# A change to a kernel

A Trainium2 kernel in raw Bass. Each change is traced through the code before it is run; then its result is given, and at the end why.

## The inputs

From the reference program:

~~~python
kernel_name = 'mk_xattn_ffn_d2_seqx_r8_9ae9b9'
~~~

The reference program's inputs, by name, type and shape:

~~~text
x: float32 [8, 128, 128]
ctx_1024: float32 [8, 128, 128]
mask_1x1xSxS2_bk1: bool [1, 1, 128, 128]
L0_xattn_Wq: float32 [128, 128]
L0_xattn_bq: float32 [128]
L0_xattn_Wk: float32 [128, 128]
L0_xattn_bk: float32 [128]
L0_xattn_Wv: float32 [128, 128]
L0_xattn_bv: float32 [128]
L0_xattn_Wo: float32 [128, 128]
L0_xattn_bo: float32 [128]
L0_xattn_rpe_table: float32 [32, 16]
L0_ffn_U1: float32 [128, 32]
L0_ffn_V1: float32 [32, 512]
L0_ffn_b1: float32 [512]
L0_ffn_U2: float32 [512, 32]
L0_ffn_V2: float32 [32, 128]
L0_ffn_b2: float32 [128]
L1_xattn_Wq: float32 [16, 128, 8]
L1_xattn_bq: float32 [16, 8]
L1_xattn_Wk: float32 [16, 128, 8]
L1_xattn_bk: float32 [16, 8]
L1_xattn_Wv: float32 [16, 128, 8]
L1_xattn_bv: float32 [16, 8]
L1_xattn_Wo: float32 [128, 128]
L1_xattn_bo: float32 [128]
L1_ffn_gate_w: float32 [16, 128]
L1_ffn_w_gate: float32 [16, 128, 64]
L1_ffn_w_up: float32 [16, 128, 64]
L1_ffn_w_down: float32 [16, 64, 128]
L1_ffn_sw_gate: float32 [128, 64]
L1_ffn_sw_up: float32 [128, 64]
L1_ffn_sw_down: float32 [64, 128]
~~~

## The kernel

This version passes the check below. Parts that the changes do not touch are left out, as marked.

~~~python
from contextlib import ExitStack
import numpy as np
import concourse.bass as bass
from concourse import mybir
F32 = mybir.dt.float32
BF16 = mybir.dt.bfloat16
U8 = mybir.dt.uint8
ACT = mybir.ActivationFunctionType
ALU = mybir.AluOpType
AX = mybir.AxisListType
BATCH, SEQ, D = 8, 128, 128
HEADS, DK = 16, 8
HALF = HEADS // 2
PAIRS = BATCH // 2
TOK = 2 * SEQ
FF, RANK = 512, 32
FCH = FF // 128
EXPERTS, HID, TOPK = 16, 64, 8
# ... lines 19 to 25 stand in the diff
Q_PART = (0, 0, 0, 1, 1, 2)
K_PART = (0, 1, 2, 0, 1, 0)
PRODS = len(Q_PART)
HROWS = PRODS * DK
SROWS = 2 * HROWS
QROWS = SROWS + 3
VW = 32
def bass_xattn_ffn_moe(nc, x_d, ctx_d, mask_d, wqk_d, wv_d, wo_d, bqk_d, bv_d, rows_d, table_d, u1t_d, v1_d, b1_d,
                       u2t_d, v2_d, gate_d, wg_d, wu_d, wd_d, swd_d, ident_d, onehot_d, expsel_d, out_d):
    rel_d = nc.dram_tensor("rel_bias_scratch", (HEADS, REL + 1), F32, kind="Internal").ap()
    with ExitStack() as ctx:
        def sb(name, shape, dt=F32):
            return ctx.enter_context(nc.sbuf_tensor(name, shape, dt))
        sems = {}
        def sem(name):
            if name not in sems:
                sems[name] = ctx.enter_context(nc.semaphore(name))
            return sems[name]
        def after(eng, name, p, n=None, of=1):
            n = of if n is None else n
            v = p * of + n
            if not (isinstance(v, int) and v <= 0):
                eng.wait_ge(sem(name), v)
        def before(eng, name, p, of=1):
            if not (isinstance(p, int) and p == 0):
# ... lines 51 to 68 stand in the diff
            if isinstance(turn, str):
                return [u for u in BODY[ring] if u in LATE]
            skip = LATE if isinstance(turn, int) and turn == 0 else FRONT if isinstance(turn, int) and turn == PAIRS - 1 else []
            return [u for u in BODY[ring] if u not in skip]
        def number(ring, name, turn):
            k, body = len(BANKS[ring]), BODY[ring]
            assert len(body) % k == 0
            n = uses(ring, turn).index(name)
            if isinstance(turn, str) and turn == "setup":
                return n % k, n // k
            if isinstance(turn, int) and turn == 0:
                n += len(SETUP[ring])
                return n % k, n // k
            n += len(SETUP[ring]) + len(uses(ring, 0))
            if isinstance(turn, str):
                n += len(body) * (PAIRS - 2) + len(uses(ring, PAIRS - 1))
                return n % k, n // k
            return n % k, turn * (len(body) // k) + (n // k - len(body) // k)
        def fill(pe, ring, name, turn):
            k, n = number(ring, name, turn)
            if not (isinstance(n, int) and n == 0):
                pe.wait_ge(sem(f"{ring}_free{k}"), n)
            return BANKS[ring][k]
        def filled(ins, ring, name, turn):
            ins.then_inc(sem(f"{ring}_full{number(ring, name, turn)[0]}"), 1)
        def read(eng, ring, name, turn):
            k, n = number(ring, name, turn)
            eng.wait_ge(sem(f"{ring}_full{k}"), n + 1)
            return BANKS[ring][k]
        def free(ins, ring, name, turn):
            ins.then_inc(sem(f"{ring}_free{number(ring, name, turn)[0]}"), 1)
        def freed(eng, ring, name, turn):
            k, n = number(ring, name, turn)
            eng.wait_ge(sem(f"{ring}_free{k}"), n + 1)
        wqk = sb("wqk", [128, 2, 2, D])
        wv = sb("wv", [128, 2, D])
        wo = sb("wo", [128, 2, D])
        bqk = sb("bqk", [128, 4])
        bqs = sb("bqs", [128, 2])
        bvb = sb("bvb", [128, 2, 2 * D])
        rowb = sb("rowb", [128, 3, 2, D])
        table = sb("table", [BUCKETS, HEADS])
        onehot = sb("onehot", [BUCKETS, REL + 1])
        u1t = sb("u1t", [RANK, D])
        v1 = sb("v1", [RANK, FF])
# ... lines 114 to 116 left out
        w1 = sb("w1", [128, FF])
        w2 = sb("w2", [128, FCH, D])
# ... lines 119 to 121 left out
        gateT = sb("gateT", [128, EXPERTS])
# ... lines 123 to 126 left out
        ident = sb("ident", [128, 128])
        identb = sb("identb", [128, 128], BF16)
# ... lines 129 to 138 stand in the diff
        res = [sb(f"res{n}", [128, 2, D]) for n in range(4)]
        xs = [None] + [sb(f"x{n}", [128, 2, D]) for n in range(1, 4)]
# ... lines 141 to 143 left out
        xcT = sb("xcT_sb", [128, 2, TOK])
# ... lines 145 to 149 left out
        qf = sb("qf", [128, 2, TOK])
        qr = sb("qr", [128, 2, TOK])
        qsp = sb("qsp", [128, 3, 2, TOK], BF16)
        kf = sb("kf", [128, 2, TOK])
        kr = sb("kr", [128, 2, TOK])
        ksp = sb("ksp", [128, 3, 2, TOK], BF16)
        qz = [sb(f"qz{l}", [QROWS, HALF, 2, TOK], BF16) for l in range(2)]
# ... lines 157 to 170 stand in the diff
        ct3 = sb("ct3", [128, 2, 2, SEQ])
        fv = sb("fv", [128, FCH, TOK])
# ... lines 173 to 192 left out
        combT = sb("combT_sb", [3 * EXPERTS, TOK], BF16)
# ... lines 194 to 199 left out
        def _(sp):
            def load_pair(p):
                sp.dma_start(x0[:], x_d[bass.ds(2 * p, 2)].rearrange("b s d -> s b d")).then_inc(sem("x0_in"), 16)
                sp.dma_start(cx[:], ctx_d[bass.ds(2 * p, 2)].rearrange("b s d -> s b d")).then_inc(sem("cx_in"), 16)
            def stack_q(l, p):
                after(sp, f"q_split{l}", p)
                for n, part in enumerate(Q_PART):
                    for hh in range(2):
                        r = 2 * DK * n + DK * hh
                        sp.dma_start(qz[l][r:r + DK, :, hh, :],
                                     qsp[64 * hh:64 * hh + 64, part, l, :]).then_inc(sem(f"qz{l}_in"), 16)
            def stack_k(l, p):
# ... lines 212 to 221 stand in the diff
            sp.dma_start(wv[:], wv_d).then_inc(sem("proj_in"), 16)
            sp.dma_start(bqk[:], bqk_d).then_inc(sem("bqk_in"), 16)
            sp.dma_start(table[:], table_d).then_inc(sem("rel_in"), 16)
            sp.dma_start(onehot[:], onehot_d).then_inc(sem("rel_in"), 16)
            sp.dma_start(mask8[:], mask_d).then_inc(sem("mask_in"), 16)
            sp.dma_start(u1t[:], u1t_d).then_inc(sem("ffw_in"), 16)
            sp.dma_start(v1[:], v1_d).then_inc(sem("ffw_in"), 16)
# ... lines 229 to 231 left out
            sp.dma_start(bvb[:], bv_d.partition_broadcast(128)).then_inc(sem("bias_in"), 16)
            sp.dma_start(rowb[:], rows_d.partition_broadcast(128)).then_inc(sem("bias_in"), 16)
# ... lines 234 to 244 stand in the diff
            stack_k(0, 0)
            stack_q(0, 0)
# ... lines 247 to 254 left out
            def store(p, first):
                after(sp, "xout", p, of=2)
                sp.dma_start(out_d[bass.ds(first, 2)].rearrange("b s d -> s b d"), xout[:]).then_inc(sem("stored"), 16)
            def body(i):
                first = isinstance(i, int) and i == 0
                last = isinstance(i, int) and i == PAIRS - 1
# ... lines 261 to 276 stand in the diff
                if not first:
                    store(i - 1, out_row)
            after(sp, "res0", 0)
            body(0)
# ... lines 281 to 288 stand in the diff
        def _(pool):
            def power(n, p):
                after(pool, f"ve{n}", p)
                pool.tensor_tensor(rstd[:, n, :], ve[:, n, :], half[:, 0:2], ALU.pow).then_inc(sem(f"rstd{n}"), 1)
            def residual(n, src):
                pool.tensor_tensor(res[n][:], src[:], rowb[:, n], ALU.add).then_inc(sem(f"res{n}"), 1)
            def split_q(l, p, turn):
                freed(pool, "m", f"q{l}", turn)
                pool.tensor_tensor(qr[:, l], qf[:, l], qsp[:, 0, l], ALU.subtract).then_inc(sem(f"q_rest{l}"), 1)
                after(pool, f"q_mid{l}", p)
# ... lines 299 to 305 stand in the diff
                after(pool, f"k_mid{l}", p)
# ... lines 307 to 313 stand in the diff
                                   vf[:].rearrange("p (b l h d) -> p b l h d", b=2, l=2, d=DK)[:, :, l],
                                   bvb[:].rearrange("p b (l h d) -> p b l h d", l=2, d=DK)[:, :, l],
                                   ALU.add).then_inc(sem(f"va{l}"), 1)
# ... lines 317 to 324 left out
            split_k(0, 0, "setup")
            split_q(0, 0, "setup")
            split_k(1, 0, "setup")
            pool.wait_ge(sem("bias_in"), 32)
            after(pool, "x0_in", 0, of=16)
# ... lines 330 to 339 stand in the diff
                p = i - 1
                if not last:
# ... lines 342 to 350 left out
                if not last:
# ... lines 352 to 364 left out
        def _(act):
            def copy_turned(dst, name, turn):
                src = read(act, "m", name, turn)
                free(act.activation(dst, src[:, 0:TOK], ACT.Copy), "m", name, turn)
            def copy_front(turn):
                src = read(act, "m", "xcT", turn)
                free(act.activation(xcT[:], src[:], ACT.Copy), "m", "xcT", turn)
# ... lines 372 to 409 stand in the diff
                    f = 2 * n + k
                    ins = act.activation(fv[:, f], src[:, k * TOK:(k + 1) * TOK], ACT.Identity, bias=b1[:, f:f + 1])
                free(ins, "m", f"ff{n}", i)
                freed(act, "m", f"ff{n}", i)
                act.activation(fs[:, 2 * n:2 * n + 2], fv[:, 2 * n:2 * n + 2], ACT.Square, scale=GELU_A ** 0.5)\
                   .then_inc(sem("fsq"), 1)
            def gelu_tanh(n, i):
                after(act, "fw", i, n + 1, 2)
                act.activation(fs[:, 2 * n:2 * n + 2], fw[:, 2 * n:2 * n + 2], ACT.Tanh, scale=GELU_C)\
                   .then_inc(sem("ftanh"), 1)
            def router_squares(p):
                after(act, "xn3", p, of=2)
                for b in range(2):
                    act.activation(sq[:, b], xn[3][:, b], ACT.Square, accum_out=ss[:, b:b + 1]).then_inc(sem("ss"), 1)
            def router_tanh(p, turn):
                freed(act, "m", "logit", turn)
                act.activation(th[:], lg[:], ACT.Tanh, scale=0.5).then_inc(sem("th"), 1)
            def copy_comb(turn):
                src = read(act, "m", "combT", turn)
                v = src[:].bitcast(BF16)[0:3 * EXPERTS, 0:TOK]
                free(act.activation(combT[:], v, ACT.Copy), "m", "combT", turn)
            def gate_tanh(c, p, turn):
                if c >= 2:
                    after(act, "ga", p, c - 1, ECH + 1)
                if c < ECH:
                    src, rows = read(act, "s", f"gu{c}", turn), 128
                else:
# ... lines 437 to 444 stand in the diff
            copy_front("setup")
            project_k(0, "setup")
            project_q(0, 0, "setup")
            middle_k(0, 0)
            middle_q(0, 0)
            top_k1(0, "setup")
# ... lines 451 to 484 stand in the diff
                if not last:
                    copy_v(i + 1, i)
# ... lines 487 to 489 left out
                copy_turned(xnT[1][:], "xn1T", i)
                if not last:
# ... lines 492 to 497 left out
                if not last:
# ... lines 499 to 504 left out
                copy_turned(xnT[2][:], "xn2T", i)
# ... lines 506 to 513 left out
            with act.Fori(1, PAIRS - 1) as i:
                body(i)
# ... lines 516 to 523 stand in the diff
            gate_tanh(1, p, "tail")
            router_tanh(p, "tail")
            copy_comb("tail")
            for c in range(2, ECH + 1):
                gate_tanh(c, p, "tail")
        @block.vector
        def _(dve):
            def variance(n, src, p):
                for b in range(2):
                    dve.bn_stats(stats[:, n, b], src[:, b]).then_inc(sem(f"stats{n}"), 1)
                after(dve, f"stats{n}", p, of=2)
# ... lines 535 to 537 left out
                after(dve, f"mv{n}", p, of=2)
                dve.tensor_scalar(ve[:, n], mv[:, n, :, 1], LN_EPS, None, ALU.add).then_inc(sem(f"ve{n}"), 1)
            def normalize(n, src, p):
                after(dve, f"rstd{n}", p)
# ... lines 542 to 579 stand in the diff
                    free(dve.transpose(ct1[:, b], src[:]), "m", f"C{l}{b}", turn)
                for b in range(2):
                    freed(dve, "m", f"C{l}{b}", turn)
                    dve.reciprocal(crc[:, b], ct1[:, b, :, :, DK]).then_inc(sem(f"crc{l}"), 1)
                for b in range(2):
                    after(dve, f"crc{l}", p, b + 1, 2)
                    dve.tensor_tensor(ct2[:, b].rearrange("p q g d -> p g q d"), ct1[:, b, :, :, 0:DK],
                                      crc[:, b].unsqueeze(3).broadcast_to([128, 4, 4, DK]), ALU.mult)\
# ... lines 588 to 591 left out
            def add_residual(l, p, turn):
                n = 1 if l == 0 else 3
                src = read(dve, "m", f"o{l}", turn)
                after(dve, f"res{n - 1}", p)
                free(dve.tensor_tensor(xs[n][:], src[:, 0:TOK].rearrange("p (b d) -> p b d", b=2), res[n - 1][:],
                                       ALU.add), "m", f"o{l}", turn)
                freed(dve, "m", f"o{l}", turn)
            def gelu_argument(n, i):
                after(dve, "fsq", i, n + 1, 2)
                h = slice(2 * n, 2 * n + 2)
                dve.scalar_tensor_tensor(fw[:, h], fs[:, h], 1.0, fv[:, h], ALU.add, ALU.mult).then_inc(sem("fw"), 1)
            def gelu_output(n, i):
                after(dve, "ftanh", i, n + 1, 2)
                h = slice(2 * n, 2 * n + 2)
                dve.scalar_tensor_tensor(fh[:, h], fs[:, h], 1.0, fv[:, h], ALU.add, ALU.mult).then_inc(sem("fh"), 1)
# ... lines 607 to 632 left out
            def router_weights(p):
                after(dve, "sel", p)
                after(dve, "th", p)
                dve.scalar_tensor_tensor(sw[:], th[:], 1.0, sel[:], ALU.add, ALU.mult).then_inc(sem("sw"), 1)
                after(dve, "sw", p)
                dve.tensor_reduce(sws[:], sw[:], AX.X, ALU.add).then_inc(sem("sws"), 1)
# ... lines 639 to 647 left out
                dve.tensor_tensor(cr[:], comb[:], csp[:, :, 0], ALU.subtract).then_inc(sem("cr"), 1)
# ... lines 649 to 651 left out
                dve.tensor_tensor(csp[:, :, 2], cr[:], csp[:, :, 1], ALU.subtract).then_inc(sem("csp"), 1)
# ... lines 653 to 669 left out
            def output(p):
                dve.wait_ge(sem("stored"), 16 * (p + 1))
                after(dve, "down", p, of=ECH + 1)
                for b in range(2):
                    dve.tensor_tensor(xout[:, b], Y_BANK[:, b * D:(b + 1) * D], xs[3][:, b], ALU.add)\
                       .then_inc(sem("xout"), 1)
            dve.memset(nmw[:], 0.0).then_inc(sem("pads"), 1)
            dve.memset(cspw[:], 0.0).then_inc(sem("pads"), 1)
            dve.wait_ge(sem("half"), 1)
            after(dve, "x0_in", 0, of=16)
            variance(0, x0, 0)
            normalize(0, x0, 0)
            for l in range(2):
                dve.memset(qz[l][:], 0.0).then_inc(sem("stacks_cleared"), 1)
                dve.memset(kst[l][64:QROWS], 1.0).then_inc(sem("kst_ones"), 1)
# ... lines 685 to 688 left out
            dve.tensor_copy(identb[:], ident[:]).then_inc(sem("identb"), 1)
            dve.wait_ge(sem("gsq"), 1)
            dve.tensor_scalar(gss[:, 0:1], gss[:, 0:1], L2_EPS * L2_EPS, None, ALU.max).then_inc(sem("gss"), 1)
# ... lines 692 to 728 stand in the diff
                    variance(3, xs[3], p)
# ... lines 730 to 759 left out
            with dve.Fori(1, PAIRS - 1) as i:
# ... lines 761 to 768 stand in the diff
            normalize(3, xs[3], p)
            router_clamp(p)
            router_best(p, "tail")
            router_weights(p)
            for c in range(ECH + 1):
                hidden(c, p, "tail")
            output(p)
        @block.tensor
        def _(pe):
            def turn_tokens(n, name, i, turn):
                after(pe, f"xn{n}", i, of=2)
                dst = fill(pe, "m", name, turn)
                for b in range(2):
                    ins = pe.transpose(dst[:, b * SEQ:(b + 1) * SEQ], xn[n][:, b], ident[:])
                filled(ins, "m", name, turn)
            def turn_front(p, turn):
                after(pe, "xn0", p, of=2)
                after(pe, "cx_in", p, of=16)
                dst = fill(pe, "m", "xcT", turn)
                for k, src in enumerate((xn[0], cx)):
                    for b in range(2):
                        t = (2 * k + b) * SEQ
                        ins = pe.transpose(dst[:, t:t + SEQ], src[:, b], ident[:])
# ... lines 792 to 812 stand in the diff
                    after(pe, f"qz{l}_in", p, of=2 * PRODS * 16)
                for c in cs:
                    dst = fill(pe, "s", f"S{l}{b}{c}", turn)
                    for s in range(4):
                        hp, hh = (4 * c + s) // 2, (4 * c + s) % 2
                        tok = slice(b * SEQ, (b + 1) * SEQ)
# ... lines 819 to 850 stand in the diff
                dst = fill(pe, "m", f"C{l}{b}", turn)
                for c in range(4):
                    freed(pe, "t", f"T{l}{b}{c}", turn)
                    for s in range(4 * c, 4 * c + 4):
                        head = HALF * (s % 2) + s // 2
                        j, g = head // 4, head % 4
                        ins = pe.matmul(dst[32 * j:32 * j + VW, g * SEQ:(g + 1) * SEQ], va[:, l, b, head],
                                        pt[:, l, b, s], start=True, stop=True)
                filled(ins, "m", f"C{l}{b}", turn)
            def attention_out(l, p, turn):
                after(pe, f"ct3{l}", p, of=2)
                dst = fill(pe, "m", f"o{l}", turn)
                for b in range(2):
                    ins = pe.matmul(dst[:, b * D:(b + 1) * D], ct3[:, l, b], wo[:, l], start=True, stop=True)
                filled(ins, "m", f"o{l}", turn)
            def ffn_up(n, i):
                if n == 0:
                    freed(pe, "m", "xn1T", i)
                dst = fill(pe, "m", f"ff{n}", i)
# ... lines 870 to 908 left out
            def down(c, p, turn):
                rows = 128 if c < ECH else HID
                freed(pe, *(("t", f"cb{c}") if c < ECH else ("m", "shared")), turn)
                for b in range(2):
                    ins = pe.matmul(Y_BANK[:, b * D:(b + 1) * D], hT[0:rows, c % 2, b * SEQ:(b + 1) * SEQ],
                                    wd[:, c] if c < ECH else swd[:], start=(c == 0 and b == 0), stop=(c == ECH),
                                    skip_group_check=True)
# ... lines 916 to 923 left out
            dst = fill(pe, "m", "w1", "setup")
            filled(pe.matmul(dst[:], u1t[:], v1[:], start=True, stop=True), "m", "w1", "setup")
            dst = fill(pe, "m", "w2", "setup")
            for n in range(FCH):
                ins = pe.matmul(dst[:, n * D:(n + 1) * D], u2t[:, n * 128:(n + 1) * 128], v2[:], start=True, stop=True)
            filled(ins, "m", "w2", "setup")
            pe.wait_ge(sem("rel_in"), 32)
            dst = fill(pe, "m", "rel0", "setup")
# ... lines 932 to 940 stand in the diff
            turn_front(0, "setup")
            pe.wait_ge(sem("proj_in"), 32)
            keys("setup")
            queries(0, "setup")
            value_rows("setup")
            pe.wait_ge(sem("identb"), 1)
            pe.wait_ge(sem("wo_in"), 16)
            pe.wait_ge(sem("kst_ones"), 2)
            def body(i):
                p = i - 1
# ... lines 951 to 986 stand in the diff
                values(0, 1, i, i)
                if not first:
                    turn_tokens(3, "xn3T", p, i)
                    logits(i)
                if not last:
                    value_rows(i)
                attention_out(0, i, i)
                if not first:
                    gate_up(0, i)
                    gate_up(1, i)
                turn_tokens(1, "xn1T", i, i)
# ... lines 998 to 1009 left out
                turn_tokens(2, "xn2T", i, i)
# ... lines 1011 to 1019 left out
            body(PAIRS - 1)
# ... lines 1021 to 1032 stand in the diff
            logits("tail")
            gate_up(0, "tail")
            gate_up(1, "tail")
            turn_weights(p, "tail")
            spread(0, "tail")
            spread(1, "tail")
            for c in range(ECH + 1):
                chunk(c, p, "tail")
def bucket_onehot():
    behind = np.maximum(np.arange(REL) - (SEQ - 1), 0)
# ... lines 1043 to 1047 left out
    out = np.zeros((BUCKETS, REL + 1), np.float32)
    out[bucket, np.arange(REL)] = 1.0
# ... lines 1050 to 1053 left out
        first = e * HID
# ... lines 1055 to 1099 left out
~~~

## The check

Each version is built for the chip and then run in the instruction-level simulator with its race detector on. The run must end, and the outputs must be finite and agree with the reference within bounds. A version can fail by a data race, a semaphore race, a deadlock, NaN or inf, wrong values, a read of memory that it has not written, or a refusal by the build. The simulator fills memory that was never written with NaN and refuses most reads of bytes that still belong to an earlier tile.

## Change 1, to the kernel above

~~~diff
--- before.py
+++ after.py
@@ -19,7 +19,7 @@
 ECH = EXPERTS * HID // 128
 BUCKETS, MAX_DISTANCE = 32, 512
 REL = 2 * SEQ - 1
-NEG = -float(2 ** 100)
+MASKED = float(2 ** 100)
 LN_EPS, L2_EPS = 1e-5, 1e-12
 GELU_C, GELU_A = 0.7978845608028654, 0.044715
 SCALE = float(DK) ** -0.5
@@ -51,18 +51,18 @@
                 eng.wait_ge(sem(name), p * of)
         bank = [ctx.enter_context(nc.psum_tensor(f"bank{i}", [128, 512], F32)) for i in range(8)]
         Y_BANK = bank[7]
-        FRONT = ["xcT", "k", "q0", "v"]
+        FRONT = ["xcT", "k0", "k1", "q0", "v0", "v1"]
         LATE = (["xn3T", "logit", "combT", "shared", "C10", "C11", "nmT10", "nmT11", "o1"]
                 + [f"{n}{c}" for n in ("gu", "cb") for c in range(ECH)]
                 + [f"{n}1{b}{c}" for n in "ST" for b in range(2) for c in range(4)])
         BODY = {
-            "m": ["nmT00", "xcT", "nmT10", "k", "q0", "nmT11", "C10", "nmT01", "C11", "C00", "o1", "C01",
-                  "xn3T", "logit", "v", "o0", "xn1T", "ff0", "ff1", "combT", "ffy", "xn2T", "q1", "shared"],
+            "m": ["xcT", "nmT10", "k0", "k1", "q0", "nmT11", "C10", "C11", "C00", "o1", "C01", "xn3T",
+                  "logit", "v0", "v1", "o0", "xn1T", "ff0", "ff1", "combT", "ffy", "xn2T", "q1", "shared"],
             "s": [f"S{lb}{c}" for lb in ("00", "10", "11", "01") for c in range(4)] + [f"gu{c}" for c in range(ECH)],
             "t": [f"T{lb}{c}" for lb in ("00", "10", "11", "01") for c in range(4)] + [f"cb{c}" for c in range(ECH)],
         }
         BANKS = {"m": bank[4:7], "s": bank[0:2], "t": bank[2:4]}
-        SETUP = {"m": ["w1", "w2", "rel0", "maskT", "gateT"] + FRONT, "s": [], "t": []}
+        SETUP = {"m": ["w1", "w2", "rel0", "gateT"] + FRONT, "s": [], "t": []}
         def uses(ring, turn):
             if isinstance(turn, str) and turn == "setup":
                 return SETUP[ring]
@@ -129,10 +129,8 @@
         expsel = sb("expsel", [3 * EXPERTS, ECH, 128], BF16)
         mask8 = sb("mask8", [SEQ, SEQ], U8)
         maskn = sb("maskn", [SEQ, SEQ])
-        masknT = sb("masknT", [SEQ, SEQ])
         relrow = sb("relrow", [HEADS, REL + 1])
         biasq = sb("biasq", [SEQ, HALF, 2, SEQ])
-        biaskp = sb("biaskp", [SEQ, 3, HALF, 2, SEQ], BF16)
         half = sb("half", [128, 4])
         x0 = sb("x0", [128, 2, D])
         cx = sb("cx", [128, 2, D])
@@ -157,14 +155,13 @@
         kst = [sb(f"kst{l}", [QROWS, HALF, TOK], BF16) for l in range(2)]
         vf = sb("vf", [128, 2 * TOK])
         va = sb("va", [128, 2, 2, HEADS, VW])
-        es = sb("es", [128, 2, 512])
+        es = sb("es", [128, 2, HEADS, SEQ])
         mx = sb("mx", [128, 2, 2, HEADS])
-        mr = sb("mr", [128, 2, 2, HEADS])
-        nmw = sb("nm", [128, 2, 2, 128], BF16)
-        nm = nmw[:, :, :, 0:3 * HEADS].rearrange("p l b (n h) -> p l b n h", n=3)
-        nmT = sb("nmT_sb", [3 * HEADS, 2, 2, SEQ], BF16)
+        mr = sb("mr", [128, 2, HEADS])
+        nmw = sb("nm", [128, 2, 128], BF16)
+        nm = nmw[:, :, 0:3 * HEADS].rearrange("p b (n h) -> p b n h", n=3)
+        nmT = sb("nmT_sb", [3 * HEADS, 2, SEQ], BF16)
         pt = sb("pt", [128, 2, 2, HEADS, SEQ])
-        biask = pt[:, 1, 0].rearrange("p (a b) q -> p a b q", b=2)
         ct1 = sb("ct1", [128, 2, 4, 4, 32])
         crc = sb("crc", [128, 2, 4, 4])
         ct2 = sb("ct2", [128, 2, 4, 4, DK])
@@ -212,10 +209,10 @@
                 for n, part in enumerate(K_PART):
                     r = 2 * DK * n
                     sp.dma_start(kst[l][r:r + 2 * DK, :, :], ksp[:, part, l, :]).then_inc(sem(f"kst{l}_in"), 16)
-            def max_rows(l, b, turn):
-                freed(sp, "m", f"nmT{l}{b}", turn)
-                sp.dma_start(qz[l][SROWS:QROWS, :, :, b * SEQ:(b + 1) * SEQ],
-                             nmT[:, l, b, :]).then_inc(sem(f"max{l}{b}_in"), 16)
+            def max_rows(b, turn):
+                freed(sp, "m", f"nmT1{b}", turn)
+                sp.dma_start(qz[1][SROWS:QROWS, :, :, b * SEQ:(b + 1) * SEQ],
+                             nmT[:, b, :]).then_inc(sem(f"max1{b}_in"), 16)
             sp.dma_start(ident[:], ident_d).then_inc(sem("ident_in"), 16)
             load_pair(0)
             sp.dma_start(wqk[:], wqk_d).then_inc(sem("proj_in"), 16)
@@ -234,11 +231,10 @@
             freed(sp, "m", "rel0", "setup")
             sp.dma_start(rel_d, relrow[:]).then_inc(sem("stored"), 16)
             sp.wait_ge(sem("stored"), 16)
-            for tile in (biasq, biask):
-                for hh in range(2):
-                    src = bass.AP(tensor=rel_d.tensor, offset=HALF * hh * (REL + 1),
-                                  ap=[[1, SEQ], [REL + 1, HALF], [1, SEQ]])
-                    sp.dma_start(tile[:, :, hh, :], src).then_inc(sem("biasqk_in"), 16)
+            for hh in range(2):
+                src = bass.AP(tensor=rel_d.tensor, offset=HALF * hh * (REL + 1),
+                              ap=[[1, SEQ], [REL + 1, HALF], [1, SEQ]])
+                sp.dma_start(biasq[:, :, hh, :], src).then_inc(sem("biasq_in"), 16)
             sp.wait_ge(sem("stacks_cleared"), 2)
             sp.wait_ge(sem("kst_ones"), 2)
             after(sp, "k_split0", 0)
@@ -261,16 +257,13 @@
                 out_row = 2 * (i - 1) if isinstance(i, int) else sp.snap(2 * i - 2)
                 if not last:
                     load_pair(i + 1)
-                max_rows(0, 0, i)
-                if not first:
-                    max_rows(1, 0, i)
-                    max_rows(1, 1, i)
-                max_rows(0, 1, i)
-                if not first:
+                if not first:
+                    max_rows(0, i)
+                    max_rows(1, i)
                     read(sp, "t", "T113", i)
                 stack_k(1, i)
                 if not last:
-                    read(sp, "t", "T013", i)
+                    after(sp, "k_split0", i + 1)
                     stack_k(0, i + 1)
                     stack_q(0, i + 1)
                 stack_q(1, i)
@@ -281,8 +274,8 @@
             with sp.Fori(1, PAIRS - 1) as i:
                 body(i)
             body(PAIRS - 1)
-            max_rows(1, 0, "tail")
-            max_rows(1, 1, "tail")
+            max_rows(0, "tail")
+            max_rows(1, "tail")
             store(PAIRS - 1, 2 * (PAIRS - 1))
             sp.wait_ge(sem("stored"), 16 * (PAIRS + 1))
         @block.gpsimd
@@ -299,7 +292,7 @@
                 pool.tensor_tensor(qsp[:, 2, l], qr[:, l], qsp[:, 1, l], ALU.subtract).then_inc(sem(f"q_split{l}"), 1)
             def split_k(l, p, turn):
                 if l == 0:
-                    freed(pool, "m", "k", turn)
+                    freed(pool, "m", "k0", turn)
                 else:
                     after(pool, "k_top1", p)
                 pool.tensor_tensor(kr[:, l], kf[:, l], ksp[:, 0, l], ALU.subtract).then_inc(sem(f"k_rest{l}"), 1)
@@ -307,7 +300,7 @@
                 pool.tensor_tensor(ksp[:, 2, l], kr[:, l], ksp[:, 1, l], ALU.subtract).then_inc(sem(f"k_split{l}"), 1)
             def add_value_bias(l, p, turn):
                 if l == 0:
-                    freed(pool, "m", "v", turn)
+                    freed(pool, "m", "v1", turn)
                 elif not (isinstance(turn, int) and turn == 0):
                     read(pool, "m", "C11", turn)
                 pool.tensor_tensor(va[:, l, :, :, 0:DK],
@@ -330,10 +323,6 @@
             residual(0, x0)
             pool.wait_ge(sem("va_cleared"), 1)
             add_value_bias(0, 0, "setup")
-            for n in range(2):
-                pool.wait_ge(sem("bias_part"), n + 1)
-                dst = biask if n == 0 else biaskp[:, 2]
-                pool.tensor_tensor(dst[:], biask[:], biaskp[:, n], ALU.subtract).then_inc(sem("bias_rest"), 1)
             def body(i):
                 first = isinstance(i, int) and i == 0
                 last = isinstance(i, int) and i == PAIRS - 1
@@ -372,38 +361,56 @@
             def project_q(l, p, turn):
                 src = read(act, "m", f"q{l}", turn)[:, 0:TOK]
                 before(act, f"qz{l}_in", p, of=2 * PRODS * 16)
-                act.activation(qf[:, l], src, ACT.Identity, bias=bqs[:, l:l + 1], scale=SCALE)
-                free(act.activation(qsp[:, 0, l], src, ACT.Identity, bias=bqs[:, l:l + 1], scale=SCALE),
+                scale = SCALE if l else -SCALE
+                act.activation(qf[:, l], src, ACT.Identity, bias=bqs[:, l:l + 1], scale=scale)
+                free(act.activation(qsp[:, 0, l], src, ACT.Identity, bias=bqs[:, l:l + 1], scale=scale),
                      "m", f"q{l}", turn)
             def middle_q(l, p):
                 after(act, f"q_rest{l}", p)
                 act.activation(qsp[:, 1, l], qr[:, l], ACT.Copy).then_inc(sem(f"q_mid{l}"), 1)
             def project_k(p, turn):
-                src = read(act, "m", "k", turn)
+                bias = lambda l: bqk[:, 2 * l + 1:2 * l + 2]
+                src = read(act, "m", "k0", turn)
                 before(act, "kst0_in", p, of=PRODS * 16)
-                bias = lambda l: bqk[:, 2 * l + 1:2 * l + 2]
                 act.activation(kf[:, 0], src[:, 0:TOK], ACT.Identity, bias=bias(0))
-                act.activation(ksp[:, 0, 0], src[:, 0:TOK], ACT.Identity, bias=bias(0))
-                free(act.activation(kf[:, 1], src[:, TOK:2 * TOK], ACT.Identity, bias=bias(1)), "m", "k", turn)
+                free(act.activation(ksp[:, 0, 0], src[:, 0:TOK], ACT.Identity, bias=bias(0)), "m", "k0", turn)
+                src = read(act, "m", "k1", turn)
+                free(act.activation(kf[:, 1], src[:, 0:TOK], ACT.Identity, bias=bias(1)), "m", "k1", turn)
             def top_k1(p, turn):
                 before(act, "kst1_in", p, of=PRODS * 16)
-                freed(act, "m", "k", turn)
+                freed(act, "m", "k1", turn)
                 act.activation(ksp[:, 0, 1], kf[:, 1], ACT.Copy).then_inc(sem("k_top1"), 1)
             def middle_k(l, p):
                 after(act, f"k_rest{l}", p)
                 act.activation(ksp[:, 1, l], kr[:, l], ACT.Copy).then_inc(sem(f"k_mid{l}"), 1)
             def copy_v(p, turn):
-                src = read(act, "m", "v", turn)
-                before(act, "va1", p)
-                free(act.activation(vf[:], src[:], ACT.Copy), "m", "v", turn)
-            def max_turned(l, b, turn):
-                src = read(act, "m", f"nmT{l}{b}", turn)
+                for b in range(2):
+                    src = read(act, "m", f"v{b}", turn)
+                    if b == 0:
+                        before(act, "va1", p)
+                    free(act.activation(vf[:, b * TOK:(b + 1) * TOK], src[:, 0:TOK], ACT.Copy), "m", f"v{b}", turn)
+            def max_turned(b, turn):
+                src = read(act, "m", f"nmT1{b}", turn)
                 v = src[:].bitcast(BF16)[0:3 * HEADS, 0:SEQ]
-                free(act.activation(nmT[:, l, b], v, ACT.Copy), "m", f"nmT{l}{b}", turn)
-            def softmax(l, b, turn):
+                free(act.activation(nmT[:, b], v, ACT.Copy), "m", f"nmT1{b}", turn)
+            def weights(b, c, i):
+                after(act, f"mx0{b}", i, c + 1, 4)
+                for s in range(4 * c, 4 * c + 4):
+                    ins = act.activation(es[:, b, s], es[:, b, s], ACT.Exp, bias=mx[:, 0, b, s:s + 1], scale=-1.0)
+                ins.then_inc(sem(f"p0{b}"), 1)
+            def copy_weights(b, c, i):
+                src = read(act, "t", f"T0{b}{c}", i)
+                free(act.activation(pt[:, 0, b, 4 * c:4 * c + 4, :], src[:], ACT.Copy), "t", f"T0{b}{c}", i)
+            def softmax0(b, i):
+                weights(b, 0, i)
+                for c in range(1, 4):
+                    weights(b, c, i)
+                    copy_weights(b, c - 1, i)
+                copy_weights(b, 3, i)
+            def softmax1(b, turn):
                 for c in range(4):
-                    src = read(act, "t", f"T{l}{b}{c}", turn)
-                    free(act.activation(pt[:, l, b, 4 * c:4 * c + 4, :], src[:], ACT.Exp), "t", f"T{l}{b}{c}", turn)
+                    src = read(act, "t", f"T1{b}{c}", turn)
+                    free(act.activation(pt[:, 1, b, 4 * c:4 * c + 4, :], src[:], ACT.Exp), "t", f"T1{b}{c}", turn)
             def gelu_input(n, i):
                 src = read(act, "m", f"ff{n}", i)
                 for k in range(2):
@@ -437,8 +444,8 @@
                     src, rows = read(act, "m", "shared", turn), HID
                 act.activation(gth[0:rows, c % 2], src[0:rows, 0:TOK], ACT.Tanh, scale=0.5).then_inc(sem("gth"), 1)
             act.wait_ge(sem("bqk_in"), 16)
-            act.activation(bqs[:], bqk[:].rearrange("p (l n) -> p n l", n=2)[:, 0, :], ACT.Copy, scale=SCALE)\
-               .then_inc(sem("bqs"), 1)
+            act.activation(bqs[:, 0:1], bqk[:, 0:1], ACT.Copy, scale=-SCALE)
+            act.activation(bqs[:, 1:2], bqk[:, 2:3], ACT.Copy, scale=SCALE).then_inc(sem("bqs"), 1)
             act.wait_ge(sem("gate_in"), 16)
             act.activation(gsq[:], gate[:], ACT.Square, accum_out=gss[:, 0:1]).then_inc(sem("gsq"), 1)
             act.wait_ge(sem("bqs"), 1)
@@ -451,34 +458,28 @@
             middle_k(1, 0)
             copy_v(0, "setup")
             act.wait_ge(sem("b1_in"), 16)
-            act.wait_ge(sem("masked"), 2)
-            act.activation(biaskp[:, 0], biask[:], ACT.Copy).then_inc(sem("bias_part"), 1)
-            act.wait_ge(sem("bias_rest"), 1)
-            act.activation(biaskp[:, 1], biask[:], ACT.Copy).then_inc(sem("bias_part"), 1)
             def body(i):
                 p = i - 1
                 first = isinstance(i, int) and i == 0
                 last = isinstance(i, int) and i == PAIRS - 1
-                max_turned(0, 0, i)
-                softmax(0, 0, i)
+                softmax0(0, i)
                 if not last:
                     copy_front(i)
                 if not first:
-                    max_turned(1, 0, i)
+                    max_turned(0, i)
                 if not last:
                     project_k(i + 1, i)
                     project_q(0, i + 1, i)
                 if not first:
-                    max_turned(1, 1, i)
-                    softmax(1, 0, i)
+                    max_turned(1, i)
+                    softmax1(0, i)
                 if not last:
                     middle_k(0, i + 1)
                 if not first:
-                    softmax(1, 1, i)
+                    softmax1(1, i)
                 if not last:
                     middle_q(0, i + 1)
-                max_turned(0, 1, i)
-                softmax(0, 1, i)
+                softmax0(1, i)
                 if not first:
                     router_squares(p)
                     copy_turned(xnT[3][:], "xn3T", i)
@@ -516,8 +517,8 @@
             body(PAIRS - 1)
             p = PAIRS - 1
             for b in range(2):
-                max_turned(1, b, "tail")
-                softmax(1, b, "tail")
+                max_turned(b, "tail")
+                softmax1(b, "tail")
             router_squares(p)
             copy_turned(xnT[3][:], "xn3T", "tail")
             gate_tanh(0, p, "tail")
@@ -542,38 +543,34 @@
                 for b in range(2):
                     dve.tensor_scalar(xn[n][:, b], src[:, b], mv[:, n, b, 0:1], rstd[:, n, b:b + 1],
                                       ALU.subtract, ALU.mult).then_inc(sem(f"xn{n}"), 1)
-            def row_max(l, b, p, turn):
-                def reduce(c, src):
-                    return dve.tensor_reduce(mx[:, l, b, 4 * c:4 * c + 4], src.rearrange("p (h k) -> p h k", h=4),
-                                             AX.X, ALU.max)
+            def row_max0(b, i):
+                def least(c):
+                    freed(dve, "s", f"S0{b}{c}", i)
+                    dve.tensor_reduce(mx[:, 0, b, 4 * c:4 * c + 4], es[:, b, 4 * c:4 * c + 4], AX.X, ALU.min)\
+                       .then_inc(sem(f"mx0{b}"), 1)
                 for c in range(4):
-                    src = read(dve, "s", f"S{l}{b}{c}", turn)
-                    if l == 0:
-                        if c >= 2:
-                            after(dve, f"mx0{b}", p, c - 1, 4)
-                        free(dve.tensor_tensor(es[:, c % 2], src[:], biasq[:, 2 * c:2 * c + 2], ALU.add),
-                             "s", f"S{l}{b}{c}", turn)
-                        if c:
-                            freed(dve, "s", f"S{l}{b}{c - 1}", turn)
-                            reduce(c - 1, es[:, (c - 1) % 2]).then_inc(sem(f"mx0{b}"), 1)
-                    else:
-                        free(reduce(c, src[:]), "s", f"S{l}{b}{c}", turn)
-                if l == 0:
-                    freed(dve, "s", f"S{l}{b}3", turn)
-                    reduce(3, es[:, 1]).then_inc(sem(f"mx0{b}"), 1)
-                    after(dve, f"mx0{b}", p, of=4)
-                else:
-                    for c in (2, 3):
-                        freed(dve, "s", f"S{l}{b}{c}", turn)
-                to, src, rest = nm[:, l, b], mx[:, l, b], mr[:, l, b]
-                dve.tensor_scalar(to[:, 0], src, -1.0, None, ALU.mult).then_inc(sem(f"nm_a{l}"), 1)
-                after(dve, f"nm_a{l}", p, b + 1, 2)
-                dve.scalar_tensor_tensor(rest, src, -1.0, to[:, 0], ALU.mult, ALU.subtract)\
-                   .then_inc(sem(f"nm_b{l}"), 1)
-                after(dve, f"nm_b{l}", p, b + 1, 2)
-                dve.tensor_copy(to[:, 1], rest).then_inc(sem(f"nm_c{l}"), 1)
-                after(dve, f"nm_c{l}", p, b + 1, 2)
-                dve.tensor_tensor(to[:, 2], rest, to[:, 1], ALU.subtract).then_inc(sem(f"nm{l}{b}"), 1)
+                    src = read(dve, "s", f"S0{b}{c}", i)
+                    free(dve.tensor_tensor(es[:, b, 4 * c:4 * c + 4], src[:].rearrange("p (h k) -> p h k", h=4),
+                                           biasq[:, 2 * c:2 * c + 2].rearrange("p a b k -> p (a b) k"), ALU.add),
+                         "s", f"S0{b}{c}", i)
+                    if c:
+                        least(c - 1)
+                least(3)
+            def row_max1(b, p, turn):
+                for c in range(4):
+                    src = read(dve, "s", f"S1{b}{c}", turn)
+                    free(dve.tensor_reduce(mx[:, 1, b, 4 * c:4 * c + 4], src[:].rearrange("p (h k) -> p h k", h=4),
+                                           AX.X, ALU.max), "s", f"S1{b}{c}", turn)
+                for c in (2, 3):
+                    freed(dve, "s", f"S1{b}{c}", turn)
+                to, src, rest = nm[:, b], mx[:, 1, b], mr[:, b]
+                dve.tensor_scalar(to[:, 0], src, -1.0, None, ALU.mult).then_inc(sem("nm_a"), 1)
+                after(dve, "nm_a", p, b + 1, 2)
+                dve.scalar_tensor_tensor(rest, src, -1.0, to[:, 0], ALU.mult, ALU.subtract).then_inc(sem("nm_b"), 1)
+                after(dve, "nm_b", p, b + 1, 2)
+                dve.tensor_copy(to[:, 1], rest).then_inc(sem("nm_c"), 1)
+                after(dve, "nm_c", p, b + 1, 2)
+                dve.tensor_tensor(to[:, 2], rest, to[:, 1], ALU.subtract).then_inc(sem(f"nm1{b}"), 1)
             def context(l, p, turn):
                 for b in range(2):
                     src = read(dve, "m", f"C{l}{b}", turn)
@@ -692,37 +689,34 @@
             dve.wait_ge(sem("gate_norm"), 1)
             dve.tensor_scalar(gsq[:], gate[:], gss[:, 1:2], None, ALU.mult).then_inc(sem("gate_normed"), 1)
             dve.wait_ge(sem("mask_in"), 16)
-            dve.tensor_scalar(maskn[:], mask8[:], NEG, None, ALU.mult).then_inc(sem("maskn"), 1)
+            dve.tensor_scalar(maskn[:], mask8[:], MASKED, None, ALU.mult).then_inc(sem("maskn"), 1)
             free(dve.tensor_copy(w1[:], read(dve, "m", "w1", "setup")[:]), "m", "w1", "setup")
             free(dve.tensor_scalar(w2[:], read(dve, "m", "w2", "setup")[:].rearrange("p (n d) -> p n d", n=FCH),
                                    0.5, None, ALU.mult), "m", "w2", "setup")
             src = read(dve, "m", "rel0", "setup")
-            free(dve.tensor_copy(relrow[:], src[0:HEADS, 0:REL + 1]), "m", "rel0", "setup")
-            free(dve.tensor_copy(masknT[:], read(dve, "m", "maskT", "setup")[:, 0:SEQ]), "m", "maskT", "setup")
+            free(dve.tensor_scalar(relrow[:], src[0:HEADS, 0:REL + 1], -1.0, None, ALU.mult), "m", "rel0", "setup")
             free(dve.tensor_copy(gateT[:], read(dve, "m", "gateT", "setup")[:, 0:EXPERTS]), "m", "gateT", "setup")
             dve.wait_ge(sem("expsel_in"), 16)
             dve.tensor_copy(expsel[:], expself[:]).then_inc(sem("expsel"), 1)
-            dve.wait_ge(sem("biasqk_in"), 64)
-            freed(dve, "m", "maskT", "setup")
-            for tile, m in ((biasq, maskn), (biask, masknT)):
-                v = tile[:].rearrange("p a b k -> p (a b) k")
-                dve.tensor_tensor(v, v, m[:].unsqueeze(1).broadcast_to([SEQ, HEADS, SEQ]), ALU.add)\
-                   .then_inc(sem("masked"), 1)
-            dve.wait_ge(sem("masked"), 2)
+            dve.wait_ge(sem("biasq_in"), 32)
+            v = biasq[:].rearrange("p a b k -> p (a b) k")
+            dve.tensor_tensor(v, v, maskn[:].unsqueeze(1).broadcast_to([SEQ, HEADS, SEQ]), ALU.add)\
+               .then_inc(sem("masked"), 1)
+            dve.wait_ge(sem("masked"), 1)
             dve.wait_ge(sem("pads"), 2)
             def body(i):
                 p = i - 1
                 first = isinstance(i, int) and i == 0
                 last = isinstance(i, int) and i == PAIRS - 1
-                row_max(0, 0, i, i)
+                row_max0(0, i)
                 if not last:
                     after(dve, "x0_in", i + 1, of=16)
                     variance(0, x0, i + 1)
                     normalize(0, x0, i + 1)
                 if not first:
-                    row_max(1, 0, p, i)
-                    row_max(1, 1, p, i)
-                row_max(0, 1, i, i)
+                    row_max1(0, p, i)
+                    row_max1(1, p, i)
+                row_max0(1, i)
                 if not first:
                     context(1, p, i)
                     add_residual(1, p, i)
@@ -761,8 +755,8 @@
                 body(i)
             body(PAIRS - 1)
             p = PAIRS - 1
-            row_max(1, 0, p, "tail")
-            row_max(1, 1, p, "tail")
+            row_max1(0, p, "tail")
+            row_max1(1, p, "tail")
             context(1, p, "tail")
             add_residual(1, p, "tail")
             variance(3, xs[3], p)
@@ -792,21 +786,20 @@
                 filled(ins, "m", "xcT", turn)
             def keys(turn):
                 freed(pe, "m", "xcT", turn)
-                dst = fill(pe, "m", "k", turn)
                 for l in range(2):
-                    ins = pe.matmul(dst[:, l * TOK:(l + 1) * TOK], wqk[:, l, 1], xcT[:, 1], start=True, stop=True)
-                filled(ins, "m", "k", turn)
+                    dst = fill(pe, "m", f"k{l}", turn)
+                    filled(pe.matmul(dst[:, 0:TOK], wqk[:, l, 1], xcT[:, 1], start=True, stop=True),
+                           "m", f"k{l}", turn)
             def queries(l, turn):
                 freed(pe, "m", "xn2T" if l else "xcT", turn)
                 dst = fill(pe, "m", f"q{l}", turn)
                 ins = pe.matmul(dst[:, 0:TOK], wqk[:, l, 0], xnT[2][:] if l else xcT[:, 0], start=True, stop=True)
                 filled(ins, "m", f"q{l}", turn)
             def value_rows(turn):
-                dst = fill(pe, "m", "v", turn)
-                for b in range(2):
-                    ins = pe.matmul(dst[:, b * TOK:(b + 1) * TOK], xcT[:, 1, b * SEQ:(b + 1) * SEQ], wv[:],
-                                    start=True, stop=True)
-                filled(ins, "m", "v", turn)
+                for b in range(2):
+                    dst = fill(pe, "m", f"v{b}", turn)
+                    filled(pe.matmul(dst[:, 0:TOK], xcT[:, 1, b * SEQ:(b + 1) * SEQ], wv[:], start=True, stop=True),
+                           "m", f"v{b}", turn)
             def scores(l, b, cs, p, turn):
                 if b == 0 and 0 in cs:
                     after(pe, f"kst{l}_in", p, of=PRODS * 16)
@@ -819,32 +812,28 @@
                         ins = pe.matmul(dst[:, s * SEQ:(s + 1) * SEQ], qz[l][0:SROWS, hp, hh, tok],
                                         kst[l][0:SROWS, hp, tok], start=True, stop=True)
                     filled(ins, "s", f"S{l}{b}{c}", turn)
-            def turn_max(l, b, p, turn):
-                after(pe, f"nm{l}{b}", p)
-                dst = fill(pe, "m", f"nmT{l}{b}", turn)
-                ins = pe.transpose(dst[:].bitcast(BF16)[:, 0:SEQ], nmw[:, l, b], identb[:])
-                filled(ins, "m", f"nmT{l}{b}", turn)
-            def add_biases(b, c, turn):
-                dst = fill(pe, "t", f"T0{b}{c}", turn)
-                for n in range(3):
-                    pe.matmul(dst[:], identb[:], biaskp[:, n, 2 * c:2 * c + 2], start=(n == 0), stop=False,
-                              skip_group_check=True)
-            def scores_turned(l, b, p, turn):
+            def turn_max(b, p, turn):
+                after(pe, f"nm1{b}", p)
+                dst = fill(pe, "m", f"nmT1{b}", turn)
+                ins = pe.transpose(dst[:].bitcast(BF16)[:, 0:SEQ], nmw[:, b], identb[:])
+                filled(ins, "m", f"nmT1{b}", turn)
+            def turn_weights0(b, cs, i):
+                for c in cs:
+                    after(pe, f"p0{b}", i, c + 1, 4)
+                    dst = fill(pe, "t", f"T0{b}{c}", i)
+                    for s in range(4):
+                        ins = pe.transpose(dst[:, s * SEQ:(s + 1) * SEQ], es[:, b, 4 * c + s], ident[:])
+                    filled(ins, "t", f"T0{b}{c}", i)
+            def scores1_turned(b, p, turn):
+                after(pe, f"max1{b}_in", p, of=16)
                 for c in range(4):
-                    if l == 1:
-                        fill(pe, "t", f"T{l}{b}{c}", turn)
-                    elif c >= 2:
-                        add_biases(b, c, turn)
-                    dst = BANKS["t"][number("t", f"T{l}{b}{c}", turn)[0]]
+                    dst = fill(pe, "t", f"T1{b}{c}", turn)
                     tok = slice(b * SEQ, (b + 1) * SEQ)
-                    if c == 0:
-                        after(pe, f"max{l}{b}_in", p, of=16)
                     for s in range(2):
                         hp = 2 * c + s
                         ins = pe.matmul(dst[:, 2 * s * SEQ:(2 * s + 2) * SEQ].rearrange("p (h q) -> p h q", h=2),
-                                        kst[l][:, hp, tok], qz[l][:, hp, :, tok], start=(l == 1), stop=True,
-                                        skip_group_check=(l == 0))
-                    filled(ins, "t", f"T{l}{b}{c}", turn)
+                                        kst[1][:, hp, tok], qz[1][:, hp, :, tok], start=True, stop=True)
+                    filled(ins, "t", f"T1{b}{c}", turn)
             def values(l, b, p, turn):
                 if b == 0:
                     after(pe, f"va{l}", p)
@@ -932,9 +921,6 @@
             ins = pe.matmul(dst[0:HEADS, 0:REL + 1], table[:], onehot[:], start=True, stop=True)
             filled(ins, "m", "rel0", "setup")
             pe.wait_ge(sem("ident_in"), 16)
-            pe.wait_ge(sem("maskn"), 1)
-            dst = fill(pe, "m", "maskT", "setup")
-            filled(pe.transpose(dst[:, 0:SEQ], maskn[:], ident[:]), "m", "maskT", "setup")
             pe.wait_ge(sem("gate_normed"), 1)
             dst = fill(pe, "m", "gateT", "setup")
             filled(pe.transpose(dst[:, 0:EXPERTS], gsq[:], ident[0:EXPERTS, 0:EXPERTS]), "m", "gateT", "setup")
@@ -951,36 +937,31 @@
                 first = isinstance(i, int) and i == 0
                 last = isinstance(i, int) and i == PAIRS - 1
                 scores(0, 0, range(4), i, i)
-                if first:
-                    pe.wait_ge(sem("bias_rest"), 2)
-                add_biases(0, 0, i)
-                add_biases(0, 1, i)
-                turn_max(0, 0, i, i)
-                scores_turned(0, 0, i, i)
+                turn_weights0(0, (0, 1), i)
+                if not first:
+                    scores(1, 0, (0, 1), p, i)
+                turn_weights0(0, (2, 3), i)
+                if not first:
+                    scores(1, 0, (2, 3), p, i)
                 if not last:
                     turn_front(i + 1, i)
                 if not first:
-                    scores(1, 0, range(4), p, i)
                     scores(1, 1, (0, 1), p, i)
-                    turn_max(1, 0, p, i)
+                    turn_max(0, p, i)
                     scores(1, 1, (2, 3), p, i)
                 if not last:
                     keys(i)
                     queries(0, i)
                 scores(0, 1, (0, 1), i, i)
                 if not first:
-                    turn_max(1, 1, p, i)
-                    scores_turned(1, 0, p, i)
+                    turn_max(1, p, i)
+                    scores1_turned(0, p, i)
                 scores(0, 1, (2, 3), i, i)
                 if not first:
-                    scores_turned(1, 1, p, i)
+                    scores1_turned(1, p, i)
                     values(1, 0, p, i)
-                turn_max(0, 1, i, i)
-                add_biases(1, 0, i)
-                add_biases(1, 1, i)
-                if not first:
                     values(1, 1, p, i)
-                scores_turned(0, 1, i, i)
+                turn_weights0(1, range(4), i)
                 values(0, 0, i, i)
                 if not first:
                     attention_out(1, p, i)
@@ -1021,12 +1002,12 @@
             p = PAIRS - 1
             scores(1, 0, range(4), p, "tail")
             scores(1, 1, (0, 1), p, "tail")
-            turn_max(1, 0, p, "tail")
+            turn_max(0, p, "tail")
             scores(1, 1, (2, 3), p, "tail")
-            scores_turned(1, 0, p, "tail")
-            turn_max(1, 1, p, "tail")
+            scores1_turned(0, p, "tail")
+            turn_max(1, p, "tail")
             values(1, 0, p, "tail")
-            scores_turned(1, 1, p, "tail")
+            scores1_turned(1, p, "tail")
             values(1, 1, p, "tail")
             attention_out(1, p, "tail")
             turn_tokens(3, "xn3T", p, "tail")
~~~

### Trace

1. Hunks in order.
- `NEG` becomes `MASKED`, with the sign flipped.
- Ring lists: `nmT00`, `nmT01` and `maskT` go; `k` and `v` split into `k0`,`k1` and `v0`,`v1`.
- Buffers: `masknT` and `biaskp` go. `es` grows to [128,2,16,128]. `nm`, `nmT` and `mr` lose the layer axis.
- SP: `max_rows` serves layer 1 only. The bias load is halved (`biasq_in`, 32). The wait on `T013` becomes a wait on `k_split0`.
- Pool: waits renamed to `k0` and `v1`; the bias split goes.
- ACT: negative scale for layer 0; `softmax0` exponentiates in SBUF and copies turned weights; `softmax1` remains.
- DVE: `row_max0` takes a minimum in `es`; `row_max1` keeps the max; `relrow` is negated.
- PE: `turn_weights0` replaces turned layer-0 scores and the bias matmuls; the body is reordered.

2. Does the ring arithmetic still hold? `m` has 24 names, divisible by 3. Setup has 4+6=10 uses. Turn 0 drops nine late names, leaving 15, so turn 1 starts at 25. For turn 3, `turn * 8 + (n // 3 - 8)` gives (73+n)//3, which matches 25+48. The tail starts at 25+48+18=91. PE fills `m` as xcT, nmT10, k0, k1, q0, nmT11, C10, C11, C00, o1, C01, xn3T, logit, v0, v1, o0, in list order. Tail order nmT10, nmT11, C10, C11, o1 also matches.

3. Rings `s` and `t` alternate over two banks. PE fills S00, S10, S11, S01, and DVE reads in that order. T00, T10, T11, T01 match `softmax0(0)`, `softmax1(0)`, `softmax1(1)`, `softmax0(1)` on ACT.

4. Can `softmax0` and PE block each other? ACT issues weights 0 and 1, copy 0, weights 2, copy 1, weights 3, copies 2 and 3. PE needs p0 count 1 for T000, 2 for T001, then copy 0 plus count 3 for T002. Between them, `scores(1, 0, (0, 1))` needs only DVE to free S002 and S003, and DVE does not wait on ACT there. No cycle.

5. Are the values right? Layer-0 q has scale and bias `-SCALE`, `relrow` is negated, and masked entries get +2^100, so `es` is minus the score. Its minimum is minus the maximum. `scale=-1.0, bias=mx` gives exp(score - max). Slot 4c+s agrees between `es`, `biasq[:, 2c:2c+2]` and `pt`. The transpose uses the fp32 `ident` into fp32 PSUM. Values hold.

6. Is `es` rewritten too early? DVE writes es[:,b] in turn i+1 after reading S0b of i+1, which PE issues after its transposes of turn i. The skill page on TensorE says matmuls complete in program order. ACT's in-place exp precedes those transposes through `p0{b}`. DVE's min waits for its add through `freed`. ACT's exp waits `mx0{b}`, count c+1. These accesses are ordered.

7. Does the lost bias split leave a needed order behind? In turn 0, SP no longer runs `max_rows(0, 0, 0)` before `stack_k(1, 0)`. The source `ksp[:, :, 1]` needs Pool's `split_k(1, 0, "setup")`. SP runs `after(sp, "res0", 0)` before `body(0)`, and Pool issues `residual(0, x0)` after `split_k(1, 0)`. That line keeps the read ordered.

8. Does `after(sp, "k_split0", i + 1)` protect what the `T013` wait protected? `stack_k(0, i + 1)` has no wait inside and overwrites `kst[0]`; `stack_q(0, i + 1)` waits only `q_split0` and overwrites `qz[0]`. The readers in turn i are `scores(0, 0, ...)` and `scores(0, 1, ...)`. Previously T013 full stood after all of them on PE.

9. Middle trip, i=1. SP first does `read(sp, "t", "T113", 1)`. PE issues `scores1_turned(1, p, i)` after `scores(0, 1, (2, 3), i, i)`. T113 full therefore implies that the last layer-0 scores have finished. Turn 2 is the same, and turn 3 restacks nothing for layer 0. Those trips close.

10. First trip, i=0. `if not first` removes the T113 wait. SP does `load_pair(1)`, `stack_k(1, 0)`, waits k_split0 ≥ 2, then writes `kst[0]`. What leads to k_split0 = 2? Pool's `split_k(0, 1)` needs `k0` freed (ACT `project_k(1)`, which needs PE k0 and k1) and `k_mid0` (ACT `middle_k(0, 1)`, after `project_q(0, 1)`, which needs PE q0). On PE the sequence is `keys(0)`, `queries(0, 0)`, then `scores(0, 1, (0, 1))`, then `scores(0, 1, (2, 3))`. Every PE event in the chain comes before those scores.

11. Could an unseen Pool line order them? Pool's body is partly left out. A later Pool event would have to depend on S01. In turn 0 DVE goes from `row_max0(1, 0)` to layer-0 context, which needs C00. On PE, C00 follows `turn_weights0(1, range(4))`, which needs ACT's `softmax0(1, 0)`. ACT issues that after `middle_q(0, 1)`, which itself needs Pool's `q_rest0` for pair 1. A Pool wait on such work before that subtraction would be a cycle. If `split_k(0)` precedes `split_q(0)` on Pool, as setup does, the chain cannot contain S01 through such work. `before(act, "kst0_in", 1, of=96)` waits only for the previous stack.

12. Hence in turn 0 the SP DMAs into `kst[0]` have no order with PE's reads of `kst[0][0:SROWS, hp, tok]` for b=1. The same holds for `qz[0]`: `q_split0` for pair 1 comes from freed q0, `q_mid0` and Pool work, none of which follows S01. Timing likely puts the matmuls first, since S012 waits only for one DVE add while the split needs several ACT and Pool passes, so values may be intact. A race detector that works by order would still report it.

13. Remaining places. `nmT` is rewritten after PE waited `max1{b}_in` of the previous pair. The `biasq_in` total of 32 equals two DMAs. `nm_a` counts two per pair, agreeing with `after(..., b + 1, 2)`. `mx` and `mr` indices fit their shapes. `es` grows by 12 KiB while 4+0.5+12 KiB of `biask` users are removed, so space is no concern. `copy_v` frees v1 last on ACT, so Pool's wait on `v1` covers both halves.

14. Weighing: arithmetic, rings and slots hold. The one open place is the turn-0 overwrite of `kst[0]` and `qz[0]` against `scores(0, 1)`, because T113 guards only later turns. The forecast is a data race in the first turn. The remaining doubt is an ordering in left-out Pool lines, or a detector that only reports accesses overlapping in time.

Verdict before the run: it fails with a data race (chance of passing: 20 in 100).

### Result

The version failed with a data race.

~~~text
RaceCondition: Single-core race (core 0)
WRITE(kst0) without proper synchronization with prior op READ(kst0) which is PE instruction #57, but this WRITE is only synchronized with PE instructions through #55. The current op is SDMA packets on HWDGE queue of SP (qSPDynamicHW) engines 0,1,2,3,4,5,6,7,8,9,10,11,12,13,14,15 (#52 on engine 0).
Prior Instruction I-2036 :  PE Matmult out=[dt.float32@bank0_set+128:[[512, 128], [1, 128]]] in=[dt.bfloat16@kst0_set+128:[[2048, 96], [1, 128]], dt.bfloat16@qz0_set+384:[[4096, 96], [1, 128]]] start_tensor_calc=True stop_tensor_calc=True tile_size=(128, 128) tile_position=(0, 0) 
Current Instruction I-113 :  SP DMACopy wait:S[k_split0]>=2 out=[dt.bfloat16@kst0_set:[[2048, 16], [256, 8], [1, 256]]] in=[dt.bfloat16@ksp_set:[[1536, 128], [1, 1], [1, 256]]] queue=qSPDynamicHW mode=Copy oob_is_err=True cce_op=AluOpType.bypass single_packet=False ant_dge_precooked=False  update:S[kst0_in]+=16
~~~

## Trying a fix

Step 12 found it: the DMA to `kst0` behind `k_split0>=2` reaches PE only through #55, while Matmult #57 still reads `kst0` and `qz0`. SP must wait for the last layer-0 scores, S013; its full count covers both stacks before either is rewritten.

~~~diff
--- before.py
+++ after.py
@@ -265,4 +265,5 @@
                 if not last:
                     after(sp, "k_split0", i + 1)
+                    read(sp, "s", "S013", i)
                     stack_k(0, i + 1)
                     stack_q(0, i + 1)
~~~

In turn 0, S013 is the fourth use of its bank, so SP waits for `s_full1` at 4; turn 1 gives 12. PE reaches S013 without any pair 1 stack, so no cycle appears, and all layer-0 score reads precede it. Later `s_full1` increments follow on PE, which keeps the wait sound. No buffer changes. The remaining risk is a second fault in a later turn or in left-out lines. Chance of passing: 83 in 100.

The patched version deadlocked.

~~~text
DeadlockException: Deadlock detected!
simulate(): machine quiescent with 35 timeline(s) still parked — deadlock:
  core 0 I-1305: parked on SemWait { wait: SyncWait { sync_type: semaphore, id: 163, ant_name: Some("m_full1"), wait_mode: sem_ge_reg, wait_value: None, wait_reg: Some("DVE_tmp_1302") }, receive_overhead_ns: 11 }
  core 0 I-206: parked on SemWait { wait: SyncWait { sync_type: semaphore, id: 127, ant_name: Some("q_split1"), wait_mode: sem_ge_reg, wait_value: None, wait_reg: Some("SP_tmp_151") }, receive_overhead_ns: 0 }
  core 0 I-2530: parked on DeviceAcquire { device: Engine { engine: PE, component: WAIT_STAGE }, role: OTHER, parts: DeviceParts { mask: 65535, mode: 0 } }
  core 0 I-2530: parked on SemWait { wait: SyncWait { sync_type: semaphore, id: 134, ant_name: Some("m_free1"), wait_mode: sem_ge_reg, wait_value: None, wait_reg: Some("PE_tmp_2514") }, receive_overhead_ns: 29 }
[cut]
~~~

### A second try, on top of the first

The first race is gone; a deadlock it hid now shows. The register waits put it inside `Fori`, with SP past the new wait and parked on `q_split1`. There `xcT` starts at use 25, so C10, o1, logit and o0 take bank 1. PE is parked on `m_free1`, DVE on `m_full1`. With `v` split in two, o0 is the third use after logit, so its fill waits for DVE to free logit. DVE likely reads o0 before logit in the left-out lines, which closes a cycle; the other bank 1 pairs do not. Before, o0 waited for xn3T. A repair must keep o0 off logit's bank while leaving `v0`, `v1` ahead of both, because Pool may need v1 early. Moving the value rows before xn3T does this.

~~~diff
--- before.py
+++ after.py
@@ -57,6 +57,6 @@
                 + [f"{n}1{b}{c}" for n in "ST" for b in range(2) for c in range(4)])
         BODY = {
-            "m": ["xcT", "nmT10", "k0", "k1", "q0", "nmT11", "C10", "C11", "C00", "o1", "C01", "xn3T",
-                  "logit", "v0", "v1", "o0", "xn1T", "ff0", "ff1", "combT", "ffy", "xn2T", "q1", "shared"],
+            "m": ["xcT", "nmT10", "k0", "k1", "q0", "nmT11", "C10", "C11", "C00", "o1", "C01", "v0",
+                  "v1", "xn3T", "logit", "o0", "xn1T", "ff0", "ff1", "combT", "ffy", "xn2T", "q1", "shared"],
             "s": [f"S{lb}{c}" for lb in ("00", "10", "11", "01") for c in range(4)] + [f"gu{c}" for c in range(ECH)],
             "t": [f"T{lb}{c}" for lb in ("00", "10", "11", "01") for c in range(4)] + [f"cb{c}" for c in range(ECH)],
@@ -968,9 +968,9 @@
                     attention_out(1, p, i)
                 values(0, 1, i, i)
+                if not last:
+                    value_rows(i)
                 if not first:
                     turn_tokens(3, "xn3T", p, i)
                     logits(i)
-                if not last:
-                    value_rows(i)
                 attention_out(0, i, i)
                 if not first:
~~~

The fill of o0 now waits for v1, which ACT frees in `copy_v`, and xn1T waits for xn3T. The fill of v0 waits for C00, v1 for o1, xn3T for C01 and logit for v0; ACT copies xn3T before v0, so no cycle appears. The list keeps 24 names, and turn 0 and the last turn keep their order. The left-out Pool and DVE order remains the risk, as does a later race. Chance of passing: 77 in 100.

The patched version passed the check.

The run confirms both patches together; it was not run on a chip, and the list move was not tried alone. That DVE reads `o0` before `logit` was guessed from left-out lines. "A repair must keep" `v0` and `v1` ahead of both is too strong: one v use before `logit` already takes `o0` off its bank. The patch cures both faults and keeps the change. It gives up having `xn3T` and `logit` ahead of the value rows. The move also makes the fill of `ff0` wait for `logit`, a pair that the try did not name; only the passing run covers it, since the DVE order there is left out.

## Why change 1 failed

By the page "Trainium Architecture — The Big Picture" of the Trainium skill, unsynchronised access by independent engines to the same memory is a real hazard. `read(sp, "t", "T013", i)` used to stand behind every layer-0 score in each turn before the last; `T113` stands there only from turn 1. On a chip, pair 1's keys could therefore be read in pair 0's scores. Whether timing would hide it was not run.

The runs showed a second fault. In a ring of three banks each use waits for the use three places back, so splitting one use into two changes which releases the fills up to three places after it wait for, even where the count still divides by 3. Fills further on may change bank, but they still wait for the same uses. Such a wait is safe only if the releasing engine gets there without data from a fill behind it on PE. The old list met this: `o0` followed `xn3T`, which ACT frees. The deadlock ended once `logit` no longer stood three places before `o0`. The cycle through DVE is only likely, because its order there is left out.

The trace in hindsight. Steps 10 and 12 decided the race. The deadlock was not foreseen: step 2 checked counts and issue order, and step 4 looked for a cycle only around `softmax0`, so "arithmetic, rings and slots hold" in step 14 was too wide. Ring `m` needed the same search for each new pair three places apart.

One false item, in step 13: "4+0.5+12 KiB of `biask` users are removed". `biask` was a view of `pt` and freed nothing. `masknT` gives 0.5 KiB and `biaskp` 12 KiB; `nmw` and `nmT` give 0.5 each and `mr` 0.125, so 13.625 KiB against 12 KiB of growth. The conclusion stands. Step 4's claim that `scores(1, 0, (0, 1))` needs only DVE is too narrow: `scores` also waits there for `kst1_in` and `qz1_in`, whose copies SP issues in the turn before.

Step 11 rested on left-out Pool lines; the first message settles that doubt for `kst[0]`. The `qz[0]` race of step 12 was never reported by itself; in the patched version the S013 wait stands before that copy too.

To carry over. When a wait before overwriting a buffer is replaced by one on the new data being ready, check that the new event, or another wait still in place, follows the buffer's last reader, separately in the first turn, where guarded waits vanish. When a use of a bank ring is split, moved or removed, recheck whose release each fill waits for from each changed place up to as many places on as the ring has banks, across the end of the turn too.
